# A change to a kernel

A Trainium2 kernel in Tile for eight cores. Each change is traced through the code before it is run; then its result is given, and at the end why.

## The inputs

From the reference program:

~~~python
kernel_name = 'mk_conv_seq_d2_conv_nchw512_f4ee38'
~~~

The reference program's inputs, by name, type and shape, before any split over the cores:

~~~text
x: bfloat16 [8, 512, 32, 32]
L0_conv_gn_weight: bfloat16 [512]
L0_conv_gn_bias: bfloat16 [512]
L0_conv_w_qkv: bfloat16 [1536, 512]
L0_conv_b_qkv: bfloat16 [1536]
L0_conv_w_proj: bfloat16 [512, 512]
L0_conv_b_proj: bfloat16 [512]
L1_conv_gamma: bfloat16 [512]
L1_conv_beta: bfloat16 [512]
L1_conv_q_w: bfloat16 [512, 512]
L1_conv_q_b: bfloat16 [512]
L1_conv_k_w: bfloat16 [512, 512]
L1_conv_k_b: bfloat16 [512]
L1_conv_v_w: bfloat16 [512, 512]
L1_conv_v_b: bfloat16 [512]
L1_conv_p_w: bfloat16 [512, 512]
L1_conv_p_b: bfloat16 [512]
~~~

## The kernel

This version passes the check below.

~~~python
from collections import deque
from contextlib import ExitStack
from concourse import bass, mybir
from concourse.libnrt import PhysicalAddress, logical_to_physical_core_id
from concourse.kernels.custom_comms.operand import get_peer_info
ET = mybir.EngineType
AF = mybir.ActivationFunctionType
OP = mybir.AluOpType
BF = mybir.dt.bfloat16
F32 = mybir.dt.float32
I32 = mybir.dt.int32
T = 1024
C = 512
LIM_LO = 2.0 ** -40
LIM_HI = 2.0 ** 40
def input_shard_spec():
    eight = ("core_a", "core_b", "hbm")
    return {"x": (eight, None, None, None), "L1_conv_k_w": (None, eight), "L1_conv_p_w": (eight, None)}
def make_identity(nc, t):
    nc.gpsimd.memset(t, 1.0)
    nc.gpsimd.affine_select(out=t, in_=t, pattern=[[-1, 128]], compare_op=OP.is_equal, fill=0.0, base=0, channel_multiplier=1)
def make_blocks(nc, t, size, value):
    n = 128 // size
    v = t.rearrange("p (g i) -> p g i", i=size)
    nc.gpsimd.memset(t, value)
    nc.gpsimd.affine_select(out=v, in_=v, pattern=[[-size, n], [0, size]], compare_op=OP.is_ge, fill=0.0, base=0, channel_multiplier=1)
    nc.gpsimd.affine_select(out=v, in_=v, pattern=[[size, n], [0, size]], compare_op=OP.is_ge, fill=0.0, base=size - 1, channel_multiplier=-1)
def kernel(tc, ins, outs):
    nc = tc.nc
    out = outs[0]
    ov = out.rearrange("b (ct p) h w -> p b ct (h w)", p=128)
    x_d = ins["x"].rearrange("b (ct p) h w -> p (b ct) (h w)", p=128)
    CH = 256
    NCH = T // CH
    with ExitStack() as es:
        const = es.enter_context(tc.tile_pool(name="const", bufs=1))
        work = es.enter_context(tc.tile_pool(name="work", bufs=1))
        pp = es.enter_context(tc.tile_pool(name="pp", bufs=2))
        pc = es.enter_context(tc.tile_pool(name="pc", bufs=2))
        small = es.enter_context(tc.tile_pool(name="small", bufs=4))
        psS = es.enter_context(tc.tile_pool(name="psS", bufs=3, space=bass.MemoryType.PSUM))
        psM = es.enter_context(tc.tile_pool(name="psM", bufs=2, space=bass.MemoryType.PSUM))
        es.enter_context(tc.manual_schedule(engines={ET.PE, ET.DVE, ET.Activation}))
        x = work.tile([128, 4, T], BF, name="x")
        for ct in range(4):
            (nc.sync if ct % 2 == 0 else nc.scalar).dma_start(out=x[:, ct], in_=x_d[:, ct])
        bq = ins["L0_conv_b_qkv"].rearrange("(hp h2 three j) -> three hp h2 j", h2=2, three=3, j=64)
        GW, GB, BQ, BP, GAM, BET, QB, VB2, PB, BV = range(10)
        names = {GW: "L0_conv_gn_weight", GB: "L0_conv_gn_bias", BP: "L0_conv_b_proj", GAM: "L1_conv_gamma", BET: "L1_conv_beta",
                 QB: "L1_conv_q_b", VB2: "L1_conv_v_b", PB: "L1_conv_p_b"}
        rows_a = const.tile([12, 128], BF, name="rows_a")
        rows_b = const.tile([28, 128], BF, name="rows_b")
        def load_vec(eng, i):
            dst = rows_a[4 * i:4 * i + 4, :] if i < 3 else rows_b[4 * i - 12:4 * i - 8, :]
            if i in names:
                eng.dma_start(out=dst, in_=ins[names[i]].rearrange("(a b) -> a b", b=128))
            else:
                eng.dma_start(out=dst.rearrange("a (h2 j) -> a h2 j", h2=2), in_=bq[0 if i == BQ else 2])
        for i in (GW, GB, BQ):
            load_vec(nc.sync, i)
        wr = [work.tile([128, 4, C], BF, name=f"wr{k}") for k in range(3)]
        wsrc = ins["L0_conv_w_qkv"].rearrange("(hp h2 three j) c -> three h2 j hp c", h2=2, three=3, j=64)
        for k in range(3):
            for h2 in range(2):
                nc.sync.dma_start(out=wr[k][64 * h2:64 * h2 + 64], in_=wsrc[k, h2])
        wks = work.tile([128, 4, 64], BF, name="wks")
        wps = work.tile([64, C], BF, name="wps")
        def load_w(name):
            t = work.tile([128, 4, C], BF, name="r_" + name)
            nc.sync.dma_start(out=t[:], in_=ins[name].rearrange("(ot p) c -> p ot c", p=128))
            return t
        w_qr = load_w("L1_conv_q_w")
        nc.sync.dma_start(out=wks[:], in_=ins["L1_conv_k_w"].rearrange("(ot p) c -> p ot c", p=128))
        nc.sync.dma_start(out=wps[:], in_=ins["L1_conv_p_w"][:, :])
        w_vr = load_w("L1_conv_v_w")
        w_pr = load_w("L0_conv_w_proj")
        for i in (BET, GAM, QB, VB2, BV, BP, PB):
            load_vec(nc.sync, i)
        warm = const.tile([128, 512], BF, name="warm")
        nc.vector.memset(warm[:], 0.0)
        warmx = const.tile([128, 1], F32, name="warmx")
        nc.scalar.activation(warmx[:], warm[:, 0:1], AF.Exp)
        ident = const.tile([128, 128], BF, name="ident")
        make_identity(nc, ident[:])
        m16 = const.tile([128, 128], F32, name="m16")
        make_blocks(nc, m16[:], 16, 1.0 / 16)
        mhalf = const.tile([128, 4], F32, name="mhalf")
        nc.gpsimd.memset(mhalf[:], -0.5)
        m64 = const.tile([128, 128], F32, name="m64")
        make_blocks(nc, m64[:], 64, 1.0 / 64 / T)
        ones = const.tile([128, 128], BF, name="ones")
        nc.gpsimd.memset(ones[:], 1.0)
        mine = const.tile([128, 640], BF, name="mine")
        nc.gpsimd.memset(mine[:, 512:640], 0.0)
        vt = [work.tile([128, 8, 65], BF, name=f"vt{i}") for i in range(8)]
        for sb in range(8):
            nc.gpsimd.memset(vt[sb][:, :, 64:65], 1.0)
        def spin(n):
            ps = psS.tile([128, 512], F32, tag="S", name="spin")
            for i in range(n):
                nc.tensor.matmul(ps[:], lhsT=warm[:, 0:128], rhs=warm[:], start=True, stop=True)
        spin(15)
        def flip_w(src, dst, ot, act=False):
            ps = psM.tile([128, 4, 128], BF, tag="m", name="tps")
            for ct in range(4):
                nc.tensor.transpose(ps[:, ct], src[:, ot, ct * 128:(ct + 1) * 128], ident[:])
            if act:
                nc.scalar.copy(dst[:, :, ot * 128:(ot + 1) * 128], ps[:])
            else:
                nc.vector.tensor_copy(dst[:, :, ot * 128:(ot + 1) * 128], ps[:])
        def affine(st, w, b):
            g = psM.tile([128, 4, 2], F32, tag="m", name="gps")
            gf = g[:].rearrange("p a b -> p (a b)")
            nc.tensor.matmul(gf, lhsT=m16[:], rhs=st[:].rearrange("p a b -> p (a b)"), start=True, stop=True)
            nc.tensor.transpose(vps[:], rows_a[:], ident[:12, :12])
            var = small.tile([128, 4], F32, name="var")
            gs = small.tile([128, 4, 2], F32, name="gs")
            nc.vector.tensor_copy(gs[:], g[:])
            nc.vector.tensor_tensor(var[:], gs[:, :, 0], gs[:, :, 0], OP.mult)
            nc.vector.tensor_tensor(var[:], gs[:, :, 1], var[:], OP.subtract)
            rs = small.tile([128, 4], F32, name="rs")
            nc.vector.tensor_scalar(var[:], in0=var[:], scalar1=0.0, scalar2=1e-5, op0=OP.max, op1=OP.add)
            nc.gpsimd.tensor_tensor(rs[:], var[:], mhalf[:, 0:4], OP.pow)
            nc.vector.tensor_copy(va[:].rearrange("p a b -> p (a b)"), vps[:])
            a = small.tile([128, 4], F32, name="a_g1")
            d = small.tile([128, 4], F32, name="d_g1")
            mw = small.tile([128, 4], F32, name="mw")
            nc.vector.tensor_tensor(mw[:], gs[:, :, 0], w, OP.mult)
            nc.vector.tensor_tensor(a[:], rs[:], w, OP.mult)
            nc.vector.tensor_tensor(d[:], rs[:], mw[:], OP.mult)
            nc.vector.tensor_tensor(d[:], b, d[:], OP.subtract)
            return a, d
        st1 = const.tile([128, 4, 2], F32, name="st1")
        junk = work.tile([128, T], BF, name="junk")
        va = const.tile([128, 3, 4], F32, name="va")
        vps = psM.tile([128, 12], BF, tag="m", name="vps")
        nc.scalar.activation(junk[:], x[:, 1], AF.Identity, scale=1.0 / T, accum_out=st1[:, 1, 0:1])
        nc.scalar.activation(junk[:], x[:, 1], AF.Square, scale=1.0 / 32, accum_out=st1[:, 1, 1:2])
        half3 = small.tile([128, 2], F32, name="half3")
        nc.scalar.activation(junk[:, 0:512], x[:, 3, 0:512], AF.Identity, scale=1.0 / T, accum_out=half3[:, 0:1])
        nc.scalar.activation(junk[:, 0:512], x[:, 3, 0:512], AF.Square, scale=1.0 / 32, accum_out=half3[:, 1:2])
        bs = {ct: small.tile([128, 2, 6], F32, name=f"bs{ct}") for ct in (0, 2, 3)}
        ag = {ct: small.tile([128, 2], F32, name=f"ag{ct}") for ct in (0, 2, 3)}
        m2 = small.tile([128, 1], F32, name="m2")
        def bn(ct, k):
            nc.vector.bn_stats(bs[ct][:, k], x[:, ct, k * 512:(k + 1) * 512])
        def agg(ct):
            nc.vector.bn_aggr(ag[ct][:], bs[ct][:].rearrange("p a b -> p (a b)"))
        def moments(ct):
            nc.vector.tensor_copy(st1[:, ct, 0:1], ag[ct][:, 0:1])
            nc.vector.scalar_tensor_tensor(st1[:, ct, 1:2], in0=ag[ct][:, 0:1], scalar=ag[ct][:, 0:1], in1=ag[ct][:, 1:2], op0=OP.mult, op1=OP.add)
        bn(0, 0)
        bn(0, 1)
        bn(2, 0)
        agg(0)
        bn(2, 1)
        moments(0)
        nc.vector.bn_stats(bs[3][:, 0], x[:, 3, 512:1024])
        agg(2)
        nc.vector.bn_aggr(ag[3][:], bs[3][:, 0])
        moments(2)
        nc.vector.scalar_tensor_tensor(m2[:], in0=ag[3][:, 0:1], scalar=ag[3][:, 0:1], in1=ag[3][:, 1:2], op0=OP.mult, op1=OP.add)
        nc.vector.scalar_tensor_tensor(st1[:, 3, 0:1], in0=ag[3][:, 0:1], scalar=0.5, in1=half3[:, 0:1], op0=OP.mult, op1=OP.add)
        nc.vector.scalar_tensor_tensor(st1[:, 3, 1:2], in0=m2[:], scalar=0.5, in1=half3[:, 1:2], op0=OP.mult, op1=OP.add)
        wT = [work.tile([128, 4, C], BF, name=f"wT{k}") for k in range(3)]
        a1, d1 = affine(st1, va[:, GW], va[:, GB])
        flip_w(wr[0], wT[0], 0, act=True)
        flip_w(wr[1], wT[1], 0, act=True)
        flip_w(wr[0], wT[0], 1, act=True)
        flip_w(wr[1], wT[1], 1, act=True)
        spin(3)
        h = work.tile([128, 4, T], BF, name="h")
        for ct in range(3):
            nc.vector.tensor_scalar(h[:, ct], in0=x[:, ct], scalar1=a1[:, ct:ct + 1], scalar2=d1[:, ct:ct + 1], op0=OP.mult, op1=OP.add)
        nc.scalar.activation(h[:, 3], x[:, 3], AF.Identity, scale=a1[:, 3:4], bias=d1[:, 3:4])
        q = [work.tile([128, T], BF, name=f"q{i}") for i in range(4)]
        k_ = [work.tile([128, T], BF, name=f"k{i}") for i in range(4)]
        aT = work.tile([128, 8, C], BF, name="aT")
        a_ = work.tile([128, 4, T], BF, name="a_")
        rall = const.tile([128, 72], F32, name="rall")
        rl0 = rall[:, 0:64].rearrange("p (a b) -> p a b", b=4)
        rl1 = rall[:, 64:72].rearrange("p (a b) -> p a b", b=2)
        rls = []
        def qk_half(hp, w, th):
            dst = (q if w == 0 else k_)[hp]
            ps = psM.tile([128, 512], F32, tag="m", name="qps")
            for ct in range(4):
                nc.tensor.matmul(ps[:], lhsT=wT[w][:, ct, hp * 128:(hp + 1) * 128], rhs=h[:, ct, th * 512:(th + 1) * 512], start=ct == 0, stop=ct == 3)
            if w == 1 and hp == 0:
                nc.scalar.copy(dst[:, th * 512:(th + 1) * 512], ps[:])
            elif w == 1:
                nc.vector.tensor_copy(dst[:, th * 512:(th + 1) * 512], ps[:])
            else:
                nc.vector.tensor_scalar(dst[:, th * 512:(th + 1) * 512], in0=ps[:], scalar1=va[:, BQ, hp:hp + 1], scalar2=None, op0=OP.add)
        def v_proj(sb):
            ps = psM.tile([128, 512], F32, tag="m", name="vps2")
            for ct in range(4):
                nc.tensor.matmul(ps[:], lhsT=h[:, ct, sb * 128:(sb + 1) * 128], rhs=wT[2][:, ct], start=ct == 0, stop=ct == 3)
            nc.vector.tensor_copy(vt[sb][:, :, 0:64], ps[:].rearrange("p (a b) -> p a b", b=64))
        def scores(hp, P, sb):
            for th in range(2):
                S = psS.tile([128, 2, 512], F32, tag="S", name="S")
                for e in range(2):
                    nc.tensor.matmul(S[:, e], lhsT=k_[hp][64 * e:64 * e + 64, sb * 128:(sb + 1) * 128],
                                     rhs=q[hp][64 * e:64 * e + 64, th * 512:(th + 1) * 512], start=True, stop=True)
                nc.scalar.activation(P[:, :, sb, th * 512:(th + 1) * 512], S[:], AF.Exp, scale=0.125)
        def attend(hp, P, e, half):
            head = 2 * hp + e
            ps = psM.tile([128, 4, 65], F32, tag="m", name="avps")
            for i in range(4):
                tb = half * 4 + i
                for sb in range(8):
                    nc.tensor.matmul(ps[:, i], lhsT=P[:, e, sb, tb * 128:(tb + 1) * 128], rhs=vt[sb][:, head], start=sb == 0, stop=sb == 7)
            r = rl0[:, 2 * head + half]
            nc.vector.reciprocal(r, ps[:, :, 64])
            nc.vector.tensor_tensor(aT[:, half * 4:half * 4 + 4, head * 64:head * 64 + 64], ps[:, :, 0:64],
                                    r.unsqueeze(2).broadcast_to([128, 4, 64]), OP.mult)
        def flip(hp, half):
            tp = psM.tile([128, 512], BF, tag="m", name="atp")
            for i in range(4):
                nc.tensor.transpose(tp[:, i * 128:(i + 1) * 128], aT[:, half * 4 + i, hp * 128:(hp + 1) * 128], ident[:])
            nc.vector.tensor_copy(a_[:, hp, half * 512:(half + 1) * 512], tp[:])
        wpT = work.tile([128, 4, C], BF, name="wpT")
        every = work.tile([128, 8, 640], BF, name="every")
        M = work.tile([128, 4, C], BF, name="M", tag="wr0")
        brow = const.tile([1, 2, C], BF, name="brow")
        vec = const.tile([128, 7, 4], F32, name="vec")
        vecb = const.tile([128, 7, 4], BF, name="vecb")
        raw = const.tile([128, 2, 4, 64], BF, name="raw")
        wpsT = const.tile([128, 4, 64], BF, name="wpsT")
        def vectors():
            ps = psM.tile([128, 28], BF, tag="m", name="vps2")
            nc.tensor.transpose(ps[:], rows_b[:], ident[:28, :28])
            nc.vector.tensor_copy(vec[:].rearrange("p a b -> p (a b)"), ps[:])
            nc.vector.tensor_copy(vecb[:].rearrange("p a b -> p (a b)"), ps[:])
        def col(i):
            return vec[:, i - 3]
        def colb(i, ct):
            return vecb[:, i - 3, ct:ct + 1]
        def flip_p():
            ps = psM.tile([128, 4, 64], BF, tag="m", name="pps")
            for mt in range(4):
                nc.tensor.transpose(ps[:, mt], wps[:, mt * 128:(mt + 1) * 128], ident[:64, :64])
            nc.vector.tensor_copy(wpsT[:], ps[:])
        def fold(i, l, r):
            ps = psM.tile([128, 4, 64], F32, tag="m", name="fps")
            for cb in range(4):
                for ot in range(4):
                    nc.tensor.matmul(ps[:, cb], lhsT=l[:, ot, cb * 128:(cb + 1) * 128], rhs=r[:, ot], start=ot == 0, stop=ot == 3)
            nc.vector.tensor_copy(raw[:, i], ps[:])
            nc.vector.tensor_tensor(mine[:, 256 * i:256 * i + 256].rearrange("p (a b) -> p a b", b=64), ps[:],
                                    col(GAM).unsqueeze(2).broadcast_to([128, 4, 64]), OP.mult)
        def fold_bias():
            ps = psM.tile([1, 2, 64], F32, tag="m", name="rps")
            for i, (b, w) in enumerate(((QB, wks), (VB2, wpsT))):
                for ct in range(4):
                    nc.tensor.matmul(ps[:, i], lhsT=colb(b, ct), rhs=w[:, ct], start=ct == 0, stop=False)
                for ct in range(4):
                    nc.tensor.matmul(ps[:, i], lhsT=colb(BET, ct), rhs=raw[:, i, ct], start=False, stop=ct == 3)
            nc.vector.tensor_copy(mine[0:1, 512:640], ps[:].rearrange("p a b -> p (a b)"))
        def gather():
            with tc.collective(replica_groups=[list(range(8))], shared_outs=[every[:]], sems=1) as cg:
                cg.remote_dma_broadcast_einops(every[:], mine[:], remote_sem=cg.sems[0], repeat="R p f -> S p R f")
                cg.wait_inc(cg.sems[0], 16, acquire=[every[:]])
        b0 = const.tile([128, 4], F32, name="b0")
        b1 = const.tile([128, 4], F32, name="b1")
        ub = const.tile([128, 4], F32, name="ub")
        def carried():
            ps = psM.tile([128, 4], F32, tag="m", name="bps")
            for ob in range(4):
                for ct in range(4):
                    nc.tensor.matmul(ps[:, ob:ob + 1], lhsT=wpT[:, ct, ob * 128:(ob + 1) * 128], rhs=colb(BV, ct), start=ct == 0, stop=ct == 3)
            nc.vector.tensor_tensor(b0[:], ps[:], col(BP), OP.add)
        def spread():
            nc.gpsimd.tensor_copy(M[:].rearrange("p ct (r i) -> p r ct i", i=64), every[:, :, 0:256].rearrange("p r (ct i) -> p r ct i", i=64))
            nc.gpsimd.tensor_copy(brow[:].rearrange("p b (r i) -> p r b i", i=64), every[0:1, :, 512:640].rearrange("p r (b i) -> p r b i", i=64))
        def gathered_bias():
            ps = psM.tile([128, 2, 4], F32, tag="m", name="gbps")
            for i in range(2):
                for cb in range(4):
                    nc.tensor.matmul(ps[:, i, cb:cb + 1], lhsT=brow[:, i, cb * 128:(cb + 1) * 128], rhs=ones[0:1, 0:1], start=True, stop=True)
            nc.vector.tensor_tensor(ub[:], ps[:, 0], col(GAM), OP.mult)
            nc.vector.tensor_tensor(b1[:], ps[:, 1], col(PB), OP.add)
        for w in range(2):
            for th in range(2):
                qk_half(0, w, th)
        qk = lambda hp: [(1.05, lambda w=w, th=th: qk_half(hp, w, th)) for w in range(2) for th in range(2)]
        av = lambda hp, e, half: (1.1, lambda: attend(hp, P[hp], e, half))
        fl = lambda hp, half: (0.3, lambda: flip(hp, half))
        fw = lambda k, ot: (0.25, lambda: flip_w(wr[k], wT[k], ot))
        fp = lambda ot: (0.25, lambda: flip_w(w_pr, wpT, ot))
        vp = [(1.05, lambda sb=sb: v_proj(sb)) for sb in range(8)]
        P = [None] * 4
        q1, q2, q3 = qk(1), qk(2), qk(3)
        fill = {
            0: [q1[0], fw(2, 0), q1[1], fw(2, 1), q1[2], fw(2, 2), q1[3], fw(2, 3)] + vp,
            1: [av(0, 0, 0), fw(0, 2), av(0, 1, 0), fw(1, 2), av(0, 0, 1), fl(0, 0), av(0, 1, 1), q2[0], fl(0, 1)] + q2[1:],
            2: [av(1, 0, 0), fw(0, 3), av(1, 1, 0), fw(1, 3), av(1, 0, 1), fl(1, 0), av(1, 1, 1), q3[0], fl(1, 1)] + q3[1:],
            3: [(0.1, vectors), av(2, 0, 0), (0.25, flip_p), (0.6, lambda: fold(0, w_qr, wks)), av(2, 1, 0), fp(0), (0.6, lambda: fold(1, w_vr, wpsT)),
                av(2, 0, 1), fl(2, 0), fp(1), av(2, 1, 1), (0.3, fold_bias), (0.0, gather), fp(2), fl(2, 1), fp(3), (0.0, spread), (0.4, carried)],
        }
        for hp in range(4):
            P[hp] = pp.tile([128, 2, 8, T], BF, tag="P", name="P")
            todo, total, done = deque(fill[hp]), sum(c for c, _ in fill[hp]), 0.0
            for sb in range(8):
                scores(hp, P[hp], sb)
                while todo and done + todo[0][0] / 2 <= total * (sb + 1) / 8 + 1e-6:
                    done += todo[0][0]
                    todo.popleft()[1]()
            while todo:
                todo.popleft()[1]()
        x1 = work.tile([128, 4, T], BF, name="x1")
        xb = work.tile([128, 4, T], BF, name="xb", tag="x")
        h2 = work.tile([128, 4, T], BF, name="h2", tag="h")
        u = work.tile([128, 4, T], BF, name="u", tag="aT")
        sAB = const.tile([128, 4, 2, 2], F32, name="sAB")
        pr = {}
        def proj(ob, th, cts):
            if (ob, th) not in pr:
                pr[ob, th] = psS.tile([128, 2, 512], F32, tag="S", name="pps")
                pr[ob + 1, th] = pr[ob, th][:, 1]
                pr[ob, th] = pr[ob, th][:, 0]
            for ct in cts:
                nc.tensor.matmul(pr[ob, th], lhsT=wpT[:, ct, ob * 128:(ob + 1) * 128],
                                 rhs=a_[:, ct, th * 512:(th + 1) * 512], start=ct == 0, stop=ct == 3)
        def finish0(ob, th):
            cols = slice(th * 512, (th + 1) * 512)
            nc.vector.scalar_tensor_tensor(x1[:, ob, cols], in0=pr[ob, th], scalar=b0[:, ob:ob + 1], in1=x[:, ob, cols], op0=OP.add, op1=OP.add, accum_out=sAB[:, ob, th, 0:1])
            nc.scalar.activation(junk[:, cols], x1[:, ob, cols], AF.Square, accum_out=sAB[:, ob, th, 1:2])
        rs2 = {}
        def stats2(o):
            g = psM.tile([128, 2, 2], F32, tag="m", name="gps2")
            for th in range(2):
                nc.tensor.matmul(g[:], lhsT=m64[:], rhs=sAB[:, o:o + 2, th], start=th == 0, stop=th == 1)
            gs = small.tile([128, 2, 2], F32, name="gs2")
            nc.vector.tensor_copy(gs[:], g[:])
            var = small.tile([128, 2], F32, name="var2")
            nc.vector.tensor_tensor(var[:], gs[:, :, 0], gs[:, :, 0], OP.mult)
            nc.vector.tensor_tensor(var[:], gs[:, :, 1], var[:], OP.subtract)
            rs = small.tile([128, 2], F32, name="rs2")
            nc.vector.tensor_scalar(var[:], in0=var[:], scalar1=0.0, scalar2=1e-5, op0=OP.max, op1=OP.add)
            nc.gpsimd.tensor_tensor(rs[:], var[:], mhalf[:, 0:2], OP.pow)
            for i in range(2):
                rs2[o + i] = gs[:, i, 0:1], rs[:, i:i + 1]
        def apply2(ob):
            m, rs = rs2[ob]
            for th in range(2):
                cols = slice(th * 512, (th + 1) * 512)
                nc.vector.tensor_scalar(h2[:, ob, cols], in0=x1[:, ob, cols], scalar1=m, scalar2=rs, op0=OP.subtract, op1=OP.mult)
        attend(3, P[3], 0, 0)
        attend(3, P[3], 1, 0)
        for ob in range(4):
            proj(ob, 0, (0, 1, 2))
        flip(3, 0)
        attend(3, P[3], 0, 1)
        for ob in range(4):
            proj(ob, 0, (3,))
        finish0(0, 0)
        finish0(1, 0)
        attend(3, P[3], 1, 1)
        proj(0, 1, (0, 1, 2))
        finish0(2, 0)
        flip(3, 1)
        finish0(3, 0)
        proj(1, 1, (0, 1, 2))
        proj(0, 1, (3,))
        proj(1, 1, (3,))
        finish0(0, 1)
        finish0(1, 1)
        proj(2, 1, (0, 1, 2))
        proj(3, 1, (0, 1, 2))
        proj(2, 1, (3,))
        proj(3, 1, (3,))
        stats2(0)
        finish0(2, 1)
        finish0(3, 1)
        gathered_bias()
        spin(7)
        apply2(0)
        apply2(1)
        ut = {}
        def u_part(cb, th, cts):
            if (cb, th) not in ut:
                if cb < 3:
                    if (cb, 0) not in ut:
                        both = psS.tile([128, T], F32, tag="S", name="ups")
                        ut[cb, 0], ut[cb, 1] = both[:, 0:512], both[:, 512:1024]
                else:
                    ut[cb, th] = psM.tile([128, 512], F32, tag="m", name="ups2")[:]
            for ct in cts:
                nc.tensor.matmul(ut[cb, th], lhsT=M[:, ct, cb * 128:(cb + 1) * 128], rhs=h2[:, ct, th * 512:(th + 1) * 512], start=ct == 0, stop=ct == 3)
        def u_all(cbs, cts):
            for cb in cbs:
                for th in range(2):
                    u_part(cb, th, cts)
        def u_out(cb, th, eng):
            cols = slice(th * 512, (th + 1) * 512)
            if eng == 0:
                nc.scalar.activation(u[:, cb, cols], ut[cb, th], AF.Identity, bias=ub[:, cb:cb + 1], scale=col(GAM)[:, cb:cb + 1])
            else:
                nc.vector.tensor_scalar(u[:, cb, cols], in0=ut[cb, th], scalar1=col(GAM)[:, cb:cb + 1], scalar2=ub[:, cb:cb + 1], op0=OP.mult, op1=OP.add)
        u_all((0, 1, 2), (0,))
        stats2(2)
        u_all((0, 1, 2), (1,))
        apply2(2)
        u_all((3,), (0, 1))
        apply2(3)
        u_all((0, 1, 2, 3), (2,))
        for cb in (3, 0, 1, 2):
            for th in range(2):
                u_part(cb, th, (3,))
            for th in range(2):
                u_out(cb, th, th)
        vn = [work.tile([128, C], BF, name=f"vn{i}", tag=f"vt{i}") for i in range(8)]
        def vn_proj(sb):
            ps = psM.tile([128, 512], F32, tag="m", name="nps")
            for ct in range(4):
                nc.tensor.matmul(ps[:], lhsT=h2[:, ct, sb * 128:(sb + 1) * 128], rhs=every[:, :, 256 + ct * 64:320 + ct * 64], start=ct == 0, stop=ct == 3)
            if sb % 2:
                nc.vector.tensor_copy(vn[sb][:], ps[:])
            else:
                nc.scalar.copy(vn[sb][:], ps[:])
        scale2 = float(C) ** -0.5
        grp = T // CH
        def scores1(ci, Pc, sg):
            S = psS.tile([128, grp, CH], F32, tag="S", name="S1")
            for i in range(grp):
                sb = sg * grp + i
                for ct in range(4):
                    nc.tensor.matmul(S[:, i], lhsT=h2[:, ct, sb * 128:(sb + 1) * 128], rhs=u[:, ct, ci * CH:(ci + 1) * CH], start=ct == 0, stop=ct == 3)
            nc.scalar.activation(Pc[:, sg * grp:(sg + 1) * grp], S[:], AF.Exp, scale=scale2)
        recv = [pp.tile([128, NCH // 2, 8, 4, CH], BF, tag="P", name="recv") for _ in range(2)]
        flag = const.tile([1, 8], I32, name="flag")
        flags = const.tile([1, 8, 8], I32, name="flags")
        nc.gpsimd.memset(flag[:], 0)
        ccs = ExitStack()
        cc = ccs.enter_context(tc.collective(replica_groups=[list(range(8))], shared_outs=[r[:] for r in recv] + [flags[:]], sems=2 * NCH + 3))
        ys = [work.tile([128, 4, CH], BF, name=f"y{ci}", tag=f"q{ci}") for ci in range(NCH)]
        def send(ci):
            cols = slice(ci * CH, (ci + 1) * CH)
            rv = recv[ci // 2][:, ci % 2]
            y = ys[ci]
            last = ci + 1 == NCH
            groups = [(ob, ob + 1) for ob in range(4)] if last else [(0, 2), (2, 4)]
            s0 = 2 * ci
            for arm in tc.SwitchCoreId([ET.Pool, ET.SP], n=128):
                rank = arm.logical % 8
                PA = lambda l: PhysicalAddress.from_phys(logical_to_physical_core_id(l, arm.node_id_4), node_id=arm.node_id_4)
                dst = PA(arm.logical - rank)
                if rank:
                    p = get_peer_info(arm.pa, dst)
                    for i, (o0, o1) in enumerate(groups):
                        cc.remote_dma(rv[:, rank, o0:o1], y[:, o0:o1], remote_sem=cc.sems[s0 + i], pid=p.peer_pid, routing_id=p.peer_routing_id, dma_engine_mask=p.peer_dma_mask)
                else:
                    if ci == 0:
                        cc.wait_entry_barrier(synchronizes=[])
                    tot = sum(get_peer_info(PA(arm.logical + j), dst).peer_dma_mask.bit_count() for j in range(1, 8))
                    for o0, o1 in groups:
                        nc.sync.dma_start(out=ov[:, 0, o0:o1, cols], in_=y[:, o0:o1])
                    for i, (o0, o1) in enumerate(groups):
                        cc.wait_inc(cc.sems[s0 + i], tot, acquire=[rv[:, :, o0:o1]])
                        for ob in range(o0, o1):
                            nc.sync.dma_start(out=ov[:, 1:8, ob, cols], in_=rv[:, 1:8, ob])
        def rowsum1(Pc):
            lp = psS.tile([128, 2], F32, tag="S", name="lps")
            for i in range(2):
                for sb in range(8):
                    nc.tensor.matmul(lp[:, i:i + 1], lhsT=Pc[:, sb, i * 128:(i + 1) * 128], rhs=ones[:, 0:1], start=sb == 0, stop=sb == 7)
            r = rl1[:, len(rls)]
            rls.append(r)
            nc.vector.reciprocal(r, lp[:])
            dg = small.tile([128, 2, 128], BF, name="dg", bufs=2)
            for i in range(2):
                nc.vector.tensor_scalar(dg[:, i], in0=ident[:], scalar1=r[:, i:i + 1], scalar2=None, op0=OP.mult)
            return dg
        def spread1(dg):
            ps = psS.tile([128, CH], F32, tag="S", name="rbps")
            nc.tensor.matmul(ps[:], lhsT=ones[:], rhs=dg[:].rearrange("p a b -> p (a b)"), start=True, stop=True)
            rl = small.tile([128, CH], F32, name="rl", bufs=2)
            nc.scalar.copy(rl[:], ps[:])
            return rl
        def raise_flag():
            hi = small.tile([128, 1], F32, name="hi")
            nc.vector.tensor_reduce(hi[:], rall[:], axis=mybir.AxisListType.X, op=OP.max)
            lo = small.tile([128, 1], F32, name="lo")
            nc.vector.tensor_reduce(lo[:], rall[:], axis=mybir.AxisListType.X, op=OP.min)
            ok = small.tile([128, 1], F32, name="ok")
            nc.vector.tensor_scalar(ok[:], in0=lo[:], scalar1=LIM_LO, scalar2=None, op0=OP.is_ge)
            nc.vector.scalar_tensor_tensor(ok[:], in0=hi[:], scalar=LIM_HI, in1=ok[:], op0=OP.is_le, op1=OP.mult)
            bad = small.tile([128, 1], BF, name="bad")
            nc.vector.tensor_scalar(bad[:], in0=ok[:], scalar1=-1.0, scalar2=1.0, op0=OP.mult, op1=OP.add)
            return bad
        def send_flag(bad):
            ps = psS.tile([1, 1], F32, tag="S", name="badps")
            nc.tensor.matmul(ps[:], lhsT=bad[:], rhs=ones[:, 0:1], start=True, stop=True)
            nc.vector.tensor_copy(flag[:, 0:1], ps[:])
        def attend1(ci, Pc, rl, ob, mid=None):
            ps = psM.tile([128, CH], F32, tag="m", name="ops")
            for sb in range(8):
                nc.tensor.matmul(ps[:], lhsT=vn[sb][:, ob * 128:(ob + 1) * 128], rhs=Pc[:, sb], start=sb == 0, stop=sb == 7)
            if mid is not None:
                rl = spread1(mid)
            tmp = small.tile([128, CH], BF, name="tmp")
            nc.vector.tensor_tensor(tmp[:], ps[:], rl[:], OP.mult)
            nc.vector.tensor_tensor(ys[ci][:, ob], tmp[:], xb[:, ob, ci * CH:(ci + 1) * CH], OP.add)
            return rl
        Pc = [pc.tile([128, 8, CH], BF, tag="Pc", name="Pc")]
        for sb in range(4):
            vn_proj(sb)
        scores1(0, Pc[0], 0)
        scores1(0, Pc[0], 1)
        vn_proj(4)
        vn_proj(5)
        dg = rowsum1(Pc[0])
        vn_proj(6)
        vn_proj(7)
        rl = spread1(dg)
        for ob in range(4):
            nc.vector.tensor_scalar(xb[:, ob], in0=x1[:, ob], scalar1=b1[:, ob:ob + 1], scalar2=None, op0=OP.add)
        for ci in range(NCH):
            more = ci + 1 < NCH
            if more:
                Pc.append(pc.tile([128, 8, CH], BF, tag="Pc", name="Pc"))
                scores1(ci + 1, Pc[ci + 1], 0)
            rl = attend1(ci, Pc[ci], rl, 0, None if more else dg)
            attend1(ci, Pc[ci], rl, 1)
            if not more:
                send_flag(bad)
            if more and ci + 2 < NCH:
                scores1(ci + 1, Pc[ci + 1], 1)
            attend1(ci, Pc[ci], rl, 2)
            if ci + 2 == NCH:
                scores1(ci + 1, Pc[ci + 1], 1)
            elif more:
                dg = rowsum1(Pc[ci + 1])
            attend1(ci, Pc[ci], rl, 3)
            if ci + 2 == NCH:
                dg = rowsum1(Pc[ci + 1])
            elif more:
                rl = spread1(dg)
            if ci + 2 == NCH:
                bad = raise_flag()
            send(ci)
        cc.remote_dma_broadcast_einops(flags[:], flag[:], remote_sem=cc.sems[2 * NCH + 2], repeat="R p f -> S p R f")
        cc.wait_inc(cc.sems[2 * NCH + 2], 16, acquire=[flags[:]])
        ccs.close()
        anybad = const.tile([1, 1], I32, name="anybad")
        nc.vector.tensor_reduce(anybad[:], flags[:].rearrange("p a b -> p (a b)"), axis=mybir.AxisListType.X, op=OP.max)
        def softmax_rows(S, scale):
            Sf = S[:].rearrange("p a b -> p (a b)")
            nm = small.tile([128, 1], F32, name="nm")
            nc.vector.tensor_reduce(nm[:], Sf, axis=mybir.AxisListType.X, op=OP.max)
            nc.vector.tensor_scalar(nm[:], in0=nm[:], scalar1=-scale, scalar2=None, op0=OP.mult)
            Pn = pc.tile([128, 8, 128], BF, tag="Pc", name="Pn")
            l = small.tile([128, 1], F32, name="lrow")
            nc.scalar.activation(Pn[:].rearrange("p a b -> p (a b)"), Sf, AF.Exp, scale=scale, bias=nm[:], accum_out=l[:])
            nc.vector.reciprocal(l[:], l[:])
            nc.vector.tensor_scalar(Pn[:], in0=Pn[:], scalar1=l[:], scalar2=None, op0=OP.mult)
            tp = psM.tile([128, 8, 128], BF, tag="m", name="ptp")
            for sb in range(8):
                nc.tensor.transpose(tp[:, sb], Pn[:, sb], ident[:])
            PT = pc.tile([128, 8, 128], BF, tag="Pc", name="PT")
            nc.vector.tensor_copy(PT[:], tp[:])
            return PT
        v = nc.values_load(anybad[0:1, 0:1], min_val=0, max_val=128)
        with tc.If(v > 0):
            x = work.tile([128, 4, T], BF, name="x", tag="x")
            h = work.tile([128, 4, T], BF, name="h", tag="h")
            for ct in range(4):
                nc.sync.dma_start(out=x[:, ct], in_=x_d[:, ct])
                nc.vector.tensor_scalar(h[:, ct], in0=x[:, ct], scalar1=a1[:, ct:ct + 1], scalar2=d1[:, ct:ct + 1], op0=OP.mult, op1=OP.add)
            q = [work.tile([128, T], BF, name=f"q{i}", tag=f"q{i}") for i in range(4)]
            k_ = [work.tile([128, T], BF, name=f"k{i}", tag=f"k{i}") for i in range(4)]
            vt = [work.tile([128, 8, 65], BF, name=f"vt{i}", tag=f"vt{i}") for i in range(8)]
            aT = work.tile([128, 8, C], BF, name="aT", tag="aT")
            for hp in range(4):
                for w in range(2):
                    for th in range(2):
                        qk_half(hp, w, th)
            for sb in range(8):
                v_proj(sb)
            for hp in range(4):
                for tb in range(8):
                    for e in range(2):
                        S = psS.tile([128, 2, 512], F32, tag="S", name="Sf")
                        for th in range(2):
                            nc.tensor.matmul(S[:, th], lhsT=q[hp][64 * e:64 * e + 64, tb * 128:(tb + 1) * 128],
                                             rhs=k_[hp][64 * e:64 * e + 64, th * 512:(th + 1) * 512], start=True, stop=True)
                        PT = softmax_rows(S, 0.125)
                        ps = psM.tile([128, 64], F32, tag="m", name="afps")
                        head = 2 * hp + e
                        for sb in range(8):
                            nc.tensor.matmul(ps[:], lhsT=PT[:, sb], rhs=vt[sb][:, head, 0:64], start=sb == 0, stop=sb == 7)
                        nc.vector.tensor_copy(aT[:, tb, head * 64:head * 64 + 64], ps[:])
                for half in range(2):
                    flip(hp, half)
            pr.clear()
            for th in range(2):
                for ob in range(4):
                    proj(ob, th, (0, 1, 2, 3))
                    finish0(ob, th)
            h2 = work.tile([128, 4, T], BF, name="h2", tag="h")
            u = work.tile([128, 4, T], BF, name="u", tag="aT")
            xb = work.tile([128, 4, T], BF, name="xb", tag="x")
            vn = [work.tile([128, C], BF, name=f"vn{i}", tag=f"vt{i}") for i in range(8)]
            for o in (0, 2):
                stats2(o)
                for ob in (o, o + 1):
                    apply2(ob)
                    nc.vector.tensor_scalar(xb[:, ob], in0=x1[:, ob], scalar1=b1[:, ob:ob + 1], scalar2=None, op0=OP.add)
            ut.clear()
            for cb in range(4):
                for th in range(2):
                    u_part(cb, th, (0, 1, 2, 3))
                for th in range(2):
                    u_out(cb, th, th)
            for sb in range(8):
                vn_proj(sb)
            yf = [work.tile([128, 4, 512], BF, name=f"yf{half}", tag=f"wr{1 + half}") for half in range(2)]
            for tb in range(8):
                S = psS.tile([128, 2, 512], F32, tag="S", name="Sf")
                for th in range(2):
                    for ct in range(4):
                        nc.tensor.matmul(S[:, th], lhsT=u[:, ct, tb * 128:(tb + 1) * 128], rhs=h2[:, ct, th * 512:(th + 1) * 512], start=ct == 0, stop=ct == 3)
                PT = softmax_rows(S, scale2)
                for ob in range(4):
                    ps = psM.tile([128, 128], F32, tag="m", name="ofps")
                    for sb in range(8):
                        nc.tensor.matmul(ps[:], lhsT=vn[sb][:, ob * 128:(ob + 1) * 128], rhs=PT[:, sb], start=sb == 0, stop=sb == 7)
                    nc.vector.tensor_tensor(yf[tb // 4][:, ob, tb % 4 * 128:tb % 4 * 128 + 128], ps[:], xb[:, ob, tb * 128:(tb + 1) * 128], OP.add)
            rf = [pp.tile([128, 8, 4, 512], BF, tag="P", name="rf") for _ in range(2)]
            with tc.collective(replica_groups=[list(range(8))], shared_outs=[r[:] for r in rf], sems=2) as cf:
                for half in range(2):
                    cf.remote_dma_broadcast_einops(rf[half][:].rearrange("p r a b -> p r (a b)"), yf[half][:].rearrange("p a b -> p (a b)"),
                                                   remote_sem=cf.sems[half], repeat="R p f -> S p R f")
                for half in range(2):
                    cf.wait_inc(cf.sems[half], 16, acquire=[rf[half][:]])
            for half in range(2):
                for ob in range(4):
                    nc.sync.dma_start(out=ov[:, :, ob, half * 512:(half + 1) * 512], in_=rf[half][:, :, ob])
~~~

## The check

Each version is built for the chip and then run in the instruction-level simulator with its race detector on. The run must end, and the outputs must be finite and agree with the reference within bounds. A version can fail by a data race, a semaphore race, a deadlock, NaN or inf, wrong values, a read of memory that it has not written, or a refusal by the build. The simulator fills memory that was never written with NaN and refuses most reads of bytes that still belong to an earlier tile. Tile gives a tile its slot at its first write; tiles of one tag take their slots in the order in which the code first writes them, while other ready work may be reordered; a deadlock over slots is found when the kernel is built.

## Change 1, to the kernel above

~~~diff
--- before.py
+++ after.py
@@ -15,7 +15,7 @@
 LIM_HI = 2.0 ** 40
 def input_shard_spec():
     eight = ("core_a", "core_b", "hbm")
-    return {"x": (eight, None, None, None), "L1_conv_k_w": (None, eight), "L1_conv_p_w": (eight, None)}
+    return {"x": (eight, None, None, None), "L0_conv_w_proj": (eight, None), "L1_conv_k_w": (None, eight), "L1_conv_p_w": (eight, None)}
 def make_identity(nc, t):
     nc.gpsimd.memset(t, 1.0)
     nc.gpsimd.affine_select(out=t, in_=t, pattern=[[-1, 128]], compare_op=OP.is_equal, fill=0.0, base=0, channel_multiplier=1)
@@ -58,11 +58,18 @@
                 eng.dma_start(out=dst.rearrange("a (h2 j) -> a h2 j", h2=2), in_=bq[0 if i == BQ else 2])
         for i in (GW, GB, BQ):
             load_vec(nc.sync, i)
-        wr = [work.tile([128, 4, C], BF, name=f"wr{k}") for k in range(3)]
+        wr = [work.tile([128, 2, C], BF, name=f"wr{k}") for k in range(2)]
         wsrc = ins["L0_conv_w_qkv"].rearrange("(hp h2 three j) c -> three h2 j hp c", h2=2, three=3, j=64)
-        for k in range(3):
+        for k in range(2):
             for h2 in range(2):
-                nc.sync.dma_start(out=wr[k][64 * h2:64 * h2 + 64], in_=wsrc[k, h2])
+                nc.sync.dma_start(out=wr[k][64 * h2:64 * h2 + 64], in_=wsrc[k, h2, :, 0:2])
+        own = work.tile([128, C], BF, name="own")
+        ownp = work.tile([64, C], BF, name="ownp")
+        pid = nc.sync.partition_id()
+        wown = ins["L0_conv_w_qkv"]
+        nc.sync.dma_start(out=own[0:64], in_=wown[bass.ds(pid * 192 + 128, 64), :])
+        nc.sync.dma_start(out=own[64:128], in_=wown[bass.ds((pid // 2) * 192 + (pid % 2) * 64 + 768, 64), :])
+        nc.sync.dma_start(out=ownp[:], in_=ins["L0_conv_w_proj"][:, :])
         wks = work.tile([128, 4, 64], BF, name="wks")
         wps = work.tile([64, C], BF, name="wps")
         def load_w(name):
@@ -73,7 +80,6 @@
         nc.sync.dma_start(out=wks[:], in_=ins["L1_conv_k_w"].rearrange("(ot p) c -> p ot c", p=128))
         nc.sync.dma_start(out=wps[:], in_=ins["L1_conv_p_w"][:, :])
         w_vr = load_w("L1_conv_v_w")
-        w_pr = load_w("L0_conv_w_proj")
         for i in (BET, GAM, QB, VB2, BV, BP, PB):
             load_vec(nc.sync, i)
         warm = const.tile([128, 512], BF, name="warm")
@@ -100,14 +106,32 @@
             for i in range(n):
                 nc.tensor.matmul(ps[:], lhsT=warm[:, 0:128], rhs=warm[:], start=True, stop=True)
         spin(15)
-        def flip_w(src, dst, ot, act=False):
-            ps = psM.tile([128, 4, 128], BF, tag="m", name="tps")
+        mine_a = const.tile([128, 4, 192], BF, name="mine_a")
+        every_a = work.tile([128, 8, 4 * 192], BF, name="every_a")
+        ea = every_a[:].rearrange("p r (ct i) -> p r ct i", i=192)
+        wT = [work.tile([128, 4, C], BF, name=f"wT{k}") for k in range(2)]
+        wpT = work.tile([128, 4, C], BF, name="wpT")
+        def flip_w(k):
+            ps = psS.tile([128, 2, 4, 128], BF, tag="S", name="tps")
+            for ot in range(2):
+                for ct in range(4):
+                    nc.tensor.transpose(ps[:, ot, ct], wr[k][:, ot, ct * 128:(ct + 1) * 128], ident[:])
+            nc.scalar.copy(wT[k][:, :, 0:128], ps[:, 0])
+            nc.scalar.copy(wT[k][:, :, 128:256], ps[:, 1])
+        def flip_own():
+            ps = psS.tile([128, 4, 192], BF, tag="S", name="ops")
             for ct in range(4):
-                nc.tensor.transpose(ps[:, ct], src[:, ot, ct * 128:(ct + 1) * 128], ident[:])
-            if act:
-                nc.scalar.copy(dst[:, :, ot * 128:(ot + 1) * 128], ps[:])
-            else:
-                nc.vector.tensor_copy(dst[:, :, ot * 128:(ot + 1) * 128], ps[:])
+                nc.tensor.transpose(ps[:, ct, 0:128], own[:, ct * 128:(ct + 1) * 128], ident[:])
+                nc.tensor.transpose(ps[:, ct, 128:192], ownp[:, ct * 128:(ct + 1) * 128], ident[:64, :64])
+            nc.vector.tensor_copy(mine_a[:], ps[:])
+        def gather_a():
+            with tc.collective(replica_groups=[list(range(8))], shared_outs=[every_a[:]], sems=1) as cg:
+                cg.remote_dma_broadcast_einops(every_a[:], mine_a[:].rearrange("p a b -> p (a b)"), remote_sem=cg.sems[0], repeat="R p f -> S p R f")
+                cg.wait_inc(cg.sems[0], 16, acquire=[every_a[:]])
+            for k in range(2):
+                nc.gpsimd.tensor_copy(wT[k][:, :, 256:512].rearrange("p ct (h i) -> p ct h i", h=4),
+                                      ea.rearrange("p (h k) ct i -> p k ct h i", k=2)[:, k, :, :, 64:128])
+            nc.gpsimd.tensor_copy(wpT[:].rearrange("p ct (r i) -> p ct r i", r=8), ea[:, :, :, 128:192].rearrange("p r ct i -> p ct r i"))
         def affine(st, w, b):
             g = psM.tile([128, 4, 2], F32, tag="m", name="gps")
             gf = g[:].rearrange("p a b -> p (a b)")
@@ -162,13 +186,12 @@
         nc.vector.scalar_tensor_tensor(m2[:], in0=ag[3][:, 0:1], scalar=ag[3][:, 0:1], in1=ag[3][:, 1:2], op0=OP.mult, op1=OP.add)
         nc.vector.scalar_tensor_tensor(st1[:, 3, 0:1], in0=ag[3][:, 0:1], scalar=0.5, in1=half3[:, 0:1], op0=OP.mult, op1=OP.add)
         nc.vector.scalar_tensor_tensor(st1[:, 3, 1:2], in0=m2[:], scalar=0.5, in1=half3[:, 1:2], op0=OP.mult, op1=OP.add)
-        wT = [work.tile([128, 4, C], BF, name=f"wT{k}") for k in range(3)]
+        flip_w(0)
+        flip_w(1)
+        flip_own()
+        gather_a()
+        spin(3)
         a1, d1 = affine(st1, va[:, GW], va[:, GB])
-        flip_w(wr[0], wT[0], 0, act=True)
-        flip_w(wr[1], wT[1], 0, act=True)
-        flip_w(wr[0], wT[0], 1, act=True)
-        flip_w(wr[1], wT[1], 1, act=True)
-        spin(3)
         h = work.tile([128, 4, T], BF, name="h")
         for ct in range(3):
             nc.vector.tensor_scalar(h[:, ct], in0=x[:, ct], scalar1=a1[:, ct:ct + 1], scalar2=d1[:, ct:ct + 1], op0=OP.mult, op1=OP.add)
@@ -195,7 +218,7 @@
         def v_proj(sb):
             ps = psM.tile([128, 512], F32, tag="m", name="vps2")
             for ct in range(4):
-                nc.tensor.matmul(ps[:], lhsT=h[:, ct, sb * 128:(sb + 1) * 128], rhs=wT[2][:, ct], start=ct == 0, stop=ct == 3)
+                nc.tensor.matmul(ps[:], lhsT=h[:, ct, sb * 128:(sb + 1) * 128], rhs=ea[:, :, ct, 0:64], start=ct == 0, stop=ct == 3)
             nc.vector.tensor_copy(vt[sb][:, :, 0:64], ps[:].rearrange("p (a b) -> p a b", b=64))
         def scores(hp, P, sb):
             for th in range(2):
@@ -220,9 +243,8 @@
             for i in range(4):
                 nc.tensor.transpose(tp[:, i * 128:(i + 1) * 128], aT[:, half * 4 + i, hp * 128:(hp + 1) * 128], ident[:])
             nc.vector.tensor_copy(a_[:, hp, half * 512:(half + 1) * 512], tp[:])
-        wpT = work.tile([128, 4, C], BF, name="wpT")
         every = work.tile([128, 8, 640], BF, name="every")
-        M = work.tile([128, 4, C], BF, name="M", tag="wr0")
+        M = [work.tile([128, 2, C], BF, name=f"M{i}", tag=f"wr{i}") for i in range(2)]
         brow = const.tile([1, 2, C], BF, name="brow")
         vec = const.tile([128, 7, 4], F32, name="vec")
         vecb = const.tile([128, 7, 4], BF, name="vecb")
@@ -272,7 +294,8 @@
                     nc.tensor.matmul(ps[:, ob:ob + 1], lhsT=wpT[:, ct, ob * 128:(ob + 1) * 128], rhs=colb(BV, ct), start=ct == 0, stop=ct == 3)
             nc.vector.tensor_tensor(b0[:], ps[:], col(BP), OP.add)
         def spread():
-            nc.gpsimd.tensor_copy(M[:].rearrange("p ct (r i) -> p r ct i", i=64), every[:, :, 0:256].rearrange("p r (ct i) -> p r ct i", i=64))
+            for i in range(2):
+                nc.gpsimd.tensor_copy(M[i][:].rearrange("p ct (r i) -> p r ct i", i=64), every[:, :, 128 * i:128 * i + 128].rearrange("p r (ct i) -> p r ct i", i=64))
             nc.gpsimd.tensor_copy(brow[:].rearrange("p b (r i) -> p r b i", i=64), every[0:1, :, 512:640].rearrange("p r (b i) -> p r b i", i=64))
         def gathered_bias():
             ps = psM.tile([128, 2, 4], F32, tag="m", name="gbps")
@@ -284,31 +307,28 @@
         for w in range(2):
             for th in range(2):
                 qk_half(0, w, th)
-        qk = lambda hp: [(1.05, lambda w=w, th=th: qk_half(hp, w, th)) for w in range(2) for th in range(2)]
-        av = lambda hp, e, half: (1.1, lambda: attend(hp, P[hp], e, half))
-        fl = lambda hp, half: (0.3, lambda: flip(hp, half))
-        fw = lambda k, ot: (0.25, lambda: flip_w(wr[k], wT[k], ot))
-        fp = lambda ot: (0.25, lambda: flip_w(w_pr, wpT, ot))
-        vp = [(1.05, lambda sb=sb: v_proj(sb)) for sb in range(8)]
-        P = [None] * 4
-        q1, q2, q3 = qk(1), qk(2), qk(3)
-        fill = {
-            0: [q1[0], fw(2, 0), q1[1], fw(2, 1), q1[2], fw(2, 2), q1[3], fw(2, 3)] + vp,
-            1: [av(0, 0, 0), fw(0, 2), av(0, 1, 0), fw(1, 2), av(0, 0, 1), fl(0, 0), av(0, 1, 1), q2[0], fl(0, 1)] + q2[1:],
-            2: [av(1, 0, 0), fw(0, 3), av(1, 1, 0), fw(1, 3), av(1, 0, 1), fl(1, 0), av(1, 1, 1), q3[0], fl(1, 1)] + q3[1:],
-            3: [(0.1, vectors), av(2, 0, 0), (0.25, flip_p), (0.6, lambda: fold(0, w_qr, wks)), av(2, 1, 0), fp(0), (0.6, lambda: fold(1, w_vr, wpsT)),
-                av(2, 0, 1), fl(2, 0), fp(1), av(2, 1, 1), (0.3, fold_bias), (0.0, gather), fp(2), fl(2, 1), fp(3), (0.0, spread), (0.4, carried)],
-        }
-        for hp in range(4):
+        def run(hp):
             P[hp] = pp.tile([128, 2, 8, T], BF, tag="P", name="P")
-            todo, total, done = deque(fill[hp]), sum(c for c, _ in fill[hp]), 0.0
             for sb in range(8):
                 scores(hp, P[hp], sb)
-                while todo and done + todo[0][0] / 2 <= total * (sb + 1) / 8 + 1e-6:
-                    done += todo[0][0]
-                    todo.popleft()[1]()
-            while todo:
-                todo.popleft()[1]()
+                for f, *a in fill[hp][sb]:
+                    f(*a)
+        P = [None] * 4
+        def av(hp, e, half):
+            attend(hp, P[hp], e, half)
+        def steps(hp):
+            return [[(qk_half, hp, 1, 1)], [(av, hp - 1, 0, 0)], [(av, hp - 1, 1, 0)], [(flip, hp - 1, 0), (qk_half, hp + 1, 0, 0)],
+                    [(av, hp - 1, 0, 1)], [(av, hp - 1, 1, 1)], [(flip, hp - 1, 1), (qk_half, hp + 1, 0, 1)], [(qk_half, hp + 1, 1, 0)]]
+        fill = [
+            [[(qk_half, 1, 0, 0)], [(qk_half, 1, 0, 1)], [(qk_half, 1, 1, 0), (v_proj, 0)], [(v_proj, 1)],
+             [(v_proj, 2), (v_proj, 3)], [(v_proj, 4)], [(v_proj, 5), (v_proj, 6)], [(v_proj, 7)]],
+            steps(1),
+            steps(2),
+            [[(qk_half, 3, 1, 1)], [(vectors,), (av, 2, 0, 0)], [(av, 2, 1, 0)], [(flip, 2, 0), (flip_p,), (fold, 0, w_qr, wks)],
+             [(av, 2, 0, 1)], [(fold, 1, w_vr, wpsT), (fold_bias,), (gather,), (spread,)], [(av, 2, 1, 1)], [(flip, 2, 1), (carried,)]],
+        ]
+        for hp in range(4):
+            run(hp)
         x1 = work.tile([128, 4, T], BF, name="x1")
         xb = work.tile([128, 4, T], BF, name="xb", tag="x")
         h2 = work.tile([128, 4, T], BF, name="h2", tag="h")
@@ -388,7 +408,7 @@
                 else:
                     ut[cb, th] = psM.tile([128, 512], F32, tag="m", name="ups2")[:]
             for ct in cts:
-                nc.tensor.matmul(ut[cb, th], lhsT=M[:, ct, cb * 128:(cb + 1) * 128], rhs=h2[:, ct, th * 512:(th + 1) * 512], start=ct == 0, stop=ct == 3)
+                nc.tensor.matmul(ut[cb, th], lhsT=M[ct // 2][:, ct % 2, cb * 128:(cb + 1) * 128], rhs=h2[:, ct, th * 512:(th + 1) * 512], start=ct == 0, stop=ct == 3)
         def u_all(cbs, cts):
             for cb in cbs:
                 for th in range(2):
@@ -616,7 +636,7 @@
                     u_out(cb, th, th)
             for sb in range(8):
                 vn_proj(sb)
-            yf = [work.tile([128, 4, 512], BF, name=f"yf{half}", tag=f"wr{1 + half}") for half in range(2)]
+            yf = [work.tile([128, 4, 512], BF, name=f"yf{half}", tag=("r_L1_conv_q_w", "r_L1_conv_v_w")[half]) for half in range(2)]
             for tb in range(8):
                 S = psS.tile([128, 2, 512], F32, tag="S", name="Sf")
                 for th in range(2):
~~~

### Trace

1. The hunks in order.
 - Shard spec: `L0_conv_w_proj` becomes `(eight, None)`.
 - Loads: `wr` shrinks to two tiles `[128,2,C]`. `own`, `ownp` and a `pid` register are new; `w_pr` goes.
 - `flip_w(k)` and `flip_own` use psS tag "S". `mine_a`, `every_a`, view `ea` and `gather_a` (one collective, one semaphore) are new. `wT` has two tiles and `wpT` moves up.
 - The flips, the gather and `spin(3)` now precede `affine`.
 - `v_proj` reads `ea[:, :, ct, 0:64]`.
 - `M` becomes two tiles on tags wr0 and wr1; `spread` and `u_part` follow.
 - The deque fill becomes a fixed `fill` list with `run(hp)`.
 - `yf` takes tags `r_L1_conv_q_w` and `r_L1_conv_v_w`.

2. Row indices of `own`. The source view is `(hp h2 three j)`, so head n starts at 192n, with q at +0, k at +64 and v at +128. `own[0:64]` starts at `pid * 192 + 128`: pid 0 gives 128, pid 3 gives 704, pid 7 gives 1472, ending at 1536, the last row. `own[64:128]` starts at `(pid // 2) * 192 + (pid % 2) * 64 + 768`: pid 0 gives 768 (head 4, q), pid 3 gives 1024 (head 5, k), pid 7 gives 1408 (head 7, k), ending at 1472. All stay in bounds. Eight cores cover heads 4 to 7 for q and k, and all eight v heads.

3. Does `pid` match the gather's R and the shard order? The groups are `list(range(8))`, and `send` takes rank from the logical id. The existing k_w and p_w shards already rely on shard r landing at R = r. The printed lines do not define `partition_id`. Its plain meaning is the logical index 0 to 7; the arithmetic on it is a register expression. A residual risk remains, but nothing printed contradicts it.

4. The two flips. `flip_w` uses `[128,2,4,128]` bf16, 2048 bytes, exactly one bank of the two-bank S slot. `flip_own` uses 4·192·2 = 1536 bytes, also one bank. Transpose outputs start at 384·ct and 384·ct+256 bytes, all multiples of 4, with even runs. `ownp` has 64 rows and uses `ident[:64, :64]`, giving `[128,64]`. Both operands start at partition 0. The shapes hold.

5. Local weights. `wsrc[k, h2, :, 0:2]` is j, hp, c = `[64,2,512]`, matching the 64-row slice of `wr[k]`. The transposed column is 128·hp + 64·h2 + j, written by ACT to wT columns 0:256. `qk_half` for hp 0 and 1 reads exactly those columns.

6. The gathered q/k columns. The destination `wT[k][:, :, 256:512]` splits to p, ct, h=4, 64. The source `(h k)` splits core r into h = r//2, k = r%2. Core 5 holds head 6, k, and lands at k = 1, h = 2, column 256+128 = 384 = 6·64. Core 7 lands at 448. `qk_half(2,...)` reads 256:384 and hp 3 reads 384:512. Each copy has three free dims and both sides are SBUF, legal for GpSimd. The `wpT` copy puts core r's 64 output rows at 64r, as in the old full transpose.

7. `v_proj`: the moving operand is `[128,8,64]` with step 768 between cores, 512 columns, into a `[128,512]` bank. Column 64r+i is head r, the layout `vt` expects. Every byte is written by the collective, with `acquire=[every_a[:]]` ahead of the read.

8. Can the early collective hang? It needs `mine_a`, which needs `flip_own` on PE and one DVE copy, both before `affine`. The Pool `pow` in `affine` may sit behind the collective wait; then `a1` and `h` merely arrive late. No core's broadcast needs its own `a1`, so no cycle across cores forms. The earlier Pool memsets and identity need nothing from it either.

9. Could the later `gather` meet increments of `gather_a`? Each opens its own collective with its own semaphore and waits for the full 16. A core leaves `gather_a` only once all contributions have landed locally. A peer could still be waiting there, but the second broadcast belongs to a separate collective context with its own entry synchronization, which `wait_entry_barrier` exposes. The buffers `every_a` and `every` are distinct, so a fast peer cannot overwrite live data.

10. PSUM slots. First writes on S: spin, tps, tps, ops, spin. The fourth takes the first spin's slot, which has no pending reader. Tag m then starts with `g` and `vps`; both are emptied by DVE copies inside `affine` before `qk_half` needs a third slot. No PE instruction blocks its own release.

11. The schedule. hp 0 makes q(1) in both halves, k(1) first half and v 0 to 7. `steps(1)` makes k(1) second half at sb 0; scores first reads columns 512 and up at sb 4. It then makes q(2) halves at sb 3 and 6 and k(2) first half at sb 7. `steps(2)` repeats this for 3, and the last list starts with `(qk_half, 3, 1, 1)`. Attend of hp-1 runs both heads before each flip. P has two slots: P[2] needs P[0], last read at sb 5 of run(1). P[3] likewise needs P[1], read for the last time in run(2).

12. Last list: `vectors` precedes both folds, `flip_p` precedes `fold(1)`, `fold_bias` follows both, then gather and spread; `carried` comes after `vectors` and reads `wpT`. All seven av/flip pieces of hp 2 and the remaining ones of hp 3 are present.

13. `M[i]` takes ct 2i and 2i+1 from `every` columns 128i to 128i+128, and `u_part` indexes `ct // 2`, `ct % 2`. The sizes equal the wr slots, whose readers ended in `flip_w`. `yf` is 4096 bytes in 4096-byte slots read last by the folds. The fallback's `v_proj` reads `ea`, never re-tagged.

14. Space: wr −8192, wT −4096, w_pr −4096, own and ownp +2048, every_a +12288, mine_a +1536, net −512 bytes.

15. Forecast: no fault found. The riskiest new access is `v_proj` and the wT copies reading `every_a`, closed by `cg.wait_inc(cg.sems[0], 16, acquire=[every_a[:]])`. What remains open is the builder's handling of the `pid` expressions and the back-to-back collectives.

Verdict before the run: it passes the check (chance of passing: 79 in 100).

### Result

The version passed the check.

## Why change 1 passed

A near version read memory that it had not written, or went out of bounds:

~~~text
concourse.bass_interp.WorkerFailure: Worker process crashed during simulation: 1 (exit code 1), 2 (exit code 1), 3 (exit code 1), 4 (exit code 1), 5 (exit code 1), 6 (exit code 1), 7 (exit code 1), 8 (exit code 1)
Worker 1 raised ValueError: own_133: access pattern [[4096, 8], [1, 4096]] at element offset 0, with 2-byte elements, spans bytes [0, 8192) of each partition, counted from the tensor's first byte there, but the tensor's bytes there are [0, 1024). On trn2 a run past the end does not wrap into the next partition: it lands on whatever is allocated after the tensor in the same one. Keep the access inside the tensor, or allocate one tensor that covers the whole range
[cut]
~~~

From that version to this one:

~~~diff
--- before.py
+++ after.py
@@ -67,8 +67,7 @@
         ownp = work.tile([64, C], BF, name="ownp")
         pid = nc.sync.partition_id()
-        wown = ins["L0_conv_w_qkv"].rearrange("(h three jo ji) c -> three h jo ji c", three=3, jo=8, ji=8)
-        nc.sync.dma_start(out=own[0:64].rearrange("(jo ji) c -> jo ji c", ji=8), in_=wown[2, bass.ds(pid, 1)].squeeze(0))
-        for k in range(2):
-            nc.sync.dma_start(out=own[64 + 32 * k:96 + 32 * k].rearrange("(h ji) c -> h ji c", ji=8), in_=wown[k, 4:8, bass.ds(pid, 1)].squeeze(1))
+        wown = ins["L0_conv_w_qkv"]
+        nc.sync.dma_start(out=own[0:64], in_=wown[bass.ds(pid * 192 + 128, 64), :])
+        nc.sync.dma_start(out=own[64:128], in_=wown[bass.ds((pid // 2) * 192 + (pid % 2) * 64 + 768, 64), :])
         nc.sync.dma_start(out=ownp[:], in_=ins["L0_conv_w_proj"][:, :])
         wks = work.tile([128, 4, 64], BF, name="wks")
@@ -131,7 +130,6 @@
                 cg.wait_inc(cg.sems[0], 16, acquire=[every_a[:]])
             for k in range(2):
-                for ct in range(4):
-                    nc.gpsimd.tensor_copy(wT[k][:, ct, 256:512].rearrange("p (h r i) -> p h r i", h=4, r=8),
-                                          ea[:, :, ct, 64 + 32 * k:96 + 32 * k].rearrange("p r (h i) -> p h r i", h=4))
+                nc.gpsimd.tensor_copy(wT[k][:, :, 256:512].rearrange("p ct (h i) -> p ct h i", h=4),
+                                      ea.rearrange("p (h k) ct i -> p k ct h i", k=2)[:, k, :, :, 64:128])
             nc.gpsimd.tensor_copy(wpT[:].rearrange("p ct (r i) -> p ct r i", r=8), ea[:, :, :, 128:192].rearrange("p r ct i -> p ct r i"))
         def affine(st, w, b):
~~~

The place most easily broken is the load of `own`, whose source rows depend on the core. The rule comes from the message and from the Trainium skill's SBUF and DMA pages: an SBUF access takes its partitions from dim 0 alone, and later dims run inside one partition.

The near version wrote `own[0:64].rearrange("(jo ji) c -> jo ji c", ji=8)`. Dim 0 stepped eight rows, 8 × 512 = 4096 elements, with count 8. `ji` and `c` merged into `[1, 4096]`, which is 8192 bytes in a partition where `own` has 1024. The count of 8 identifies this first load; its q/k loads had `h` = 4 outermost and the same kind of split, but the message does not name them.

This version writes `own[0:64]` and `own[64:128]` as they stand: 64 partitions, 512 elements each. The choice of core is on the DRAM side, as it was in the near version, but each load now takes 64 consecutive source rows and needs no split of the destination: `bass.ds(pid * 192 + 128, 64)` and `bass.ds((pid // 2) * 192 + (pid % 2) * 64 + 768, 64)`. The highest v row is below 7·192 + 128 + 64 = 1536. The q/k slices run from 768 to at most 1472, one head's q or k per core.

The unpacking copy fits: core r = 2h + k supplies head 4 + h to `wT[k]`, and `acquire=[every_a[:]]` makes it and `v_proj` wait for the data.

On a chip. No chip run of this version is shown, and a pass in the simulator leaves that open.

The trace in hindsight. The forecast was right. Steps 2, 6 and 7 carried it, by the source rows and the unpacking. No step tested the destination pattern of the `own` loads, the point on which the near version failed.

Step 8, "behind the collective wait": `wait_inc` holds no engine; later accesses of `every_a` wait, which on Pool are the unpacking copies, and `pow` can be late behind those. Step 9, "waits for the full 16" and "leaves `gather_a` only once all contributions have landed": it executes nothing, and later accesses of `every_a` wait. Step 12, "All seven av/flip pieces of hp 2": there are six, four attends and two flips.

Step 9's "own entry synchronization" and step 3's meaning of `partition_id` were guesses. The pass settles the id mapping and the two collectives for the simulator only.

To carry over. When a load is made to depend on the core id, check the SBUF side as well as the source rows: the partitions must come from dim 0 alone, so no rearrange may split the partition dim into a later dim.
